# Two-layer relational graph convolution with mean aggregation, residual and layer normalisation

A Trainium2 kernel in raw Bass, and a series of changes to it. Each change is traced through the code, then its result is given.

For each relation but one, sync loads weight halves into `w_raw`, ACT and DVE split them into a high and a low part, and PE multiplies the node features by them into the `prod` banks. ACT copies each of these products to `y_stage`, and sync stores it to the DRAM tensor `y`. The gpsimd engine then gathers rows of `y` by `bucket_index` into a ring of slots, where out-of-range indices leave a slot's row untouched. ACT and DVE split each gathered tile into a high and a low part, PE sums it by target node with one-hot matrices into `agg`, and DVE adds the sums to `acc`. All five engines run their own instruction streams, and only explicit semaphore counts order them across the two layers.

## The inputs

The reference program's inputs, by name, type and shape:

~~~text
x: float32 [1250, 768]
src: int32 [21250]
dst: int32 [21250]
edge_type_8: int32 [21250]
L0_gnn_W1: float32 [8, 768, 768]
L0_gnn_root1: float32 [768, 768]
L0_gnn_b1: float32 [768]
L0_gnn_W2: float32 [8, 768, 768]
L0_gnn_root2: float32 [768, 768]
L0_gnn_b2: float32 [768]
~~~

## The kernel

This version passes the check below. Parts that the changes do not touch are left out, as marked.

~~~python
import math
from contextlib import ExitStack
from itertools import islice
import concourse.bass as bass
from concourse import mybir
def rgcn_residual_layernorm(nc, x, src, dst, etype, w_all, b1, b2, out):
    f32, f32r, bf16, i32 = mybir.dt.float32, mybir.dt.float32r, mybir.dt.bfloat16, mybir.dt.int32
    f16 = mybir.dt.float16
    ALU, ACT, AX = mybir.AluOpType, mybir.ActivationFunctionType, mybir.AxisListType
    N, D = x.shape
    E = src.shape[0]
    Q = w_all.shape[0]
    R = Q // 2 - 1
    P = 128
    K = D // P
    HALF = D // 2
    T = -(-N // P)
    NT = -(-N // T)
    ROWS = [min(NT, N - t * NT) for t in range(T)]
    LOG_P = P.bit_length() - 1
    EP = max(p for p in range(1, P + 1) if E % p == 0)
    EJ = E // EP
    NB = R * T
    SEG = 2 * T
    MEAN_EDGES = NT * E / N / R
    FULL = int(MEAN_EDGES // P)
    OVER = 2
    BLOCKS = FULL + OVER
    assert FULL == 2 and R == 8
    DIV_SHIFT = 17
    DIV = -(-2 ** DIV_SHIFT // NT)
    assert all(d * DIV >> DIV_SHIFT == d // NT for d in range(N)) and N * DIV < 2 ** 24
    SPILL = -(-E // P)
    SLOTS = BLOCKS * P
    NOWHERE = 1 << 20
    TILES = [FULL] * (R - 2) + [FULL + 1, FULL + OVER]
    PLAIN = FULL * T
    BEHIND = [sum(TILES[:g]) * T for g in range(R + 1)]
    LAYER = BEHIND[R]
    THIRD = R * PLAIN
    OVERS = THIRD + T
    NSPLIT = 4
    EARLY = 3
    SOONER = 6
    NRAW = 5
    NWIDE = NRAW + 2
    AHEAD = 2
    EVEN, PARTS = 112, 2
    assert min(ROWS) > EVEN
    assert PLAIN % NSPLIT == 0 and all(n * T % NRAW == 0 for n in TILES)
    STEPS = 2 * T
    BANKS = 4
    CJ = 10
    CHUNKS = EJ // CJ
    ROOT1 = R - 1
    TABLE_END = R // 2
    TABLE_AT = 2 * STEPS + 10
# ... lines 58 to 61 left out
    WARM = 12
    EPS = 1e-5
    assert T % 2 == 0 and STEPS % BANKS == 0 and EJ % CJ == 0 and CHUNKS < STEPS and R == 8 and T == 10
    ctx = ExitStack()
    with ctx:
        def sb(name, shape, dt=f32):
            return ctx.enter_context(nc.sbuf_tensor(name, shape, dt))
        def sem(name):
            return ctx.enter_context(nc.semaphore(name))
        y = nc.dram_tensor("y", (R * N, D), f32).ap()
        inv_table = nc.dram_tensor("inv_table", (P * NB, 1), f32).ap()
        table = nc.dram_tensor("spill_table", (P * SPILL, 2), i32).ap()
# ... lines 74 to 113 left out
        base = -(-top // 32) * 32
        def at(name, shape, dt, offset):
            return nc.alloc_sbuf_tensor_at(name, shape, dt, offset=base + offset * 4)
        A0, G0, X0 = 0, T * D, (T + NRAW + 2 * NSPLIT) * D
# ... lines 118 to 126 left out
        EF = A0 + max(-(-SEG * EJ * 3 // 16) * 8, CJ * SLOTS)
# ... lines 128 to 132 left out
        K0 = G0 + NB * EJ // 2
        KEYED = T * 3 + NB * 2
        keyed = at("keyed", [EP, 2, CJ, KEYED], f16, K0)
        key_hot = at("key_hot", [EP, 2, CJ, NB], bf16, K0 + -(-CJ * KEYED // 8) * 8)
        assert K0 + CJ * (KEYED + NB) + 8 <= X0
        edge_i = at("edge_i", [EP, 4, EJ], i32, K0)
        spill_i = at("spill_i", [EP, 4, EJ], i32, A0)
        dst_hot = at("dst_hot", [EP, 2, CJ, P], bf16, X0)
        assert 2 * CJ * P * 2 <= 2 * D * 4
        prod = ctx.enter_context(nc.psum_tensor("prod", [P, BANKS, 512], f32))
        agg = ctx.enter_context(nc.psum_tensor("agg", [P, 2, 2, 512], f32))
        def block_sums(b):
            return (agg[:, 0, 1, 0:2 * NB], agg[:, 1, 0, 0:2 * NB], agg[:, 1, 1, 0:3 * T],
                    agg[:, 1, 1, P:P + 5 * T])[b]
        def turned(n, hh, t):
            return agg[:, t % 2, hh, 0:HALF] if n == 0 else prod[:, hh, 0:HALF]
# ... lines 149 to 180 left out
        w_high_ready = sem("w_high_ready")
        w_low_ready = sem("w_low_ready")
        prod_done = sem("prod_done")
        y_staged = sem("y_staged")
        y_stored = [sem(f"y_stored{s}") for s in range(BANKS)]
        root_kept = sem("root_kept")
        raw_loaded = [sem(f"raw_loaded{s}") for s in range(NWIDE)]
        high_ready = sem("high_ready")
        low_ready = sem("low_ready")
        one_hot_ready = sem("one_hot_ready")
        tile_used = sem("tile_used")
        bucket_added = sem("bucket_added")
        residual_loaded = [sem(f"residual_loaded{t}") for t in range(T)]
# ... lines 194 to 212 left out
        spill_multiplied = [sem(f"spill_multiplied{l}") for l in range(2)]
        def unit(q, h):
            return 2 * q + h
        def parts_of(t):
            return slice(0, EVEN), slice(EVEN, ROWS[t])
        def behind(g):
            return LAYER * (g // R) + BEHIND[g % R] if isinstance(g, int) else PLAIN * (g - R) + LAYER
        def tiles(g):
            return TILES[g % R] if isinstance(g, int) else FULL
        def folded(g, b):
            return isinstance(g, int) and g % R >= R - 2 and b == tiles(g) - 1
        def scaled(g):
            return isinstance(g, int) and g % R == R - 1
        def first_of(g, t):
            if isinstance(g, int) and g == R - 2:
                return behind(g) + SOONER * TILES[R - 1] + tiles(g) * t
            if isinstance(g, int) and g == R - 1 and t < SOONER:
                return behind(R - 2) + tiles(g) * t
            return behind(g) + tiles(g) * t
        def tile_range(g, t):
            start = first_of(g, t) - behind(g) if isinstance(g, int) else tiles(g) * t
            return range(start, start + tiles(g))
        PAIRED = BEHIND[R - 2]
        def raw_slot(g, i):
            n = behind(g) + i if isinstance(g, int) else LAYER + i
            return n % NWIDE if n < PAIRED else (n - PAIRED) % NRAW
        def loads_of(slot, n):
            return sum(m % NWIDE == slot for m in range(min(n, PAIRED))) + \
                sum((m - PAIRED) % NRAW == slot for m in range(PAIRED, n))
        def loads_before(g, i):
            if isinstance(g, int):
                return loads_of(raw_slot(g, i), behind(g) + i)
            return (g - R) * (PLAIN // NRAW) + loads_of(raw_slot(g, i), LAYER + i)
        def freed_by(g, i):
            if not isinstance(g, int):
                return behind(g) + i - NRAW + 1
            n = behind(g) + i
            return 1 + max([m for m in range(n) if (m % NWIDE if m < PAIRED else (m - PAIRED) % NRAW) == raw_slot(g, i)],
                           default=-1)
        def raw_rows(slot):
            return raw[:, slot, :] if slot < NRAW else x_rows[:, slot - NRAW, :]
        def one_before(g, t):
            if g == R - 2 and t == 0:
                return R - 1, SOONER - 1
            if g == R - 1 and t == 0:
                return R - 3, T - 1
            if g == R - 1 and t == SOONER:
                return R - 2, T - 1
            return (g, t - 1) if t else (g - 1, T - 1)
        def order_of(g, t):
            if isinstance(g, int) and g == R - 2:
                return T * g + SOONER + t
            if isinstance(g, int) and g == R - 1 and t < SOONER:
                return T * (R - 2) + t
            return T * g + t
        def spill_tile(g):
            return SOONER if g < R else 0
        def split_slot(g, i):
            return (i + (behind(g) if isinstance(g, int) else LAYER)) % NSPLIT
        def column_of(r, t, b):
            return (r * T + t) * FULL + b if b < FULL else THIRD + t if isinstance(r, int) and r == 0 else \
                OVERS + t * OVER + b - FULL
        def stored_before(layer, r):
            return layer * (R - 1) + r - 1
        def two_relations(g, r):
            first = 2 if g == 0 else 0
            return lambda s: [("sum", g + n // T, r + n // T, n % T) for n in range(2 * T)
                              if s == first + (STEPS - 1 - first) * n // (2 * T - 1)]
        def pair_of(q):
            return two_relations(2 * (q - TABLE_END), 2 * (q - TABLE_END) + 1)
        def chunks_at(step):
            n = step - TABLE_AT
            return range(n * 2 // 3, min((n + 1) * 2 // 3, CHUNKS)) if n >= 0 else range(0)
        def one_relation(g, r):
            return lambda s: [("sum", g, r, t) for t in range(T) if s == 3 + (STEPS - 4) * t // (T - 1)]
        def sooner_sums(s):
            return [("sum", R - 1, R - 1, t) for t in range(SOONER) if s == 3 + (T - 4) * t // (SOONER - 1)]
        def averaging(g, n):
            def actions(s):
                todo = [("average", g, 0, s - T)] if s >= T else sooner_sums(s) if g < R else []
                if s > T:
                    todo.append(("turn", n, None, s - T - 1))
                return todo
            return actions
        def last_sums(s):
            return [("sum", R - 1, R - 1, t) for t in range(SOONER, T) if s == 4 + 3 * (t - SOONER)]
        def sums_behind(sums, s):
            return sum(len(sums(n)) for n in range(s))
        def completing(s):
            turn = [("turn", 1, None, T - 1)] if s == 0 else [("turn", 2, None, s - T - 1)] if s > T else []
            return last_sums(s) + turn
        def turning_x(s):
            return [("turn", 0, None, s + 2)] if s + 2 < T else []
        def last_turns(s):
            return [("turn", 2, None, T - 1)] if s == 0 else []
        def finishing(s):
            turn = [("turn", 3, None, T - 1)] if s == 0 else []
            return turn + [("sum", 2 * R - 1, R - 1, t) for t in finished(s)]
        SPILL_STEP = (2, 0)
        LEAD = 2
# ... lines 313 to 319 left out
        def last_parts(t):
            return [s for s in range(STEPS) if last_part(s)[1] == t]
        def last_pair(t):
            return (prod[:, 2:4, 0:HALF], agg[:, 0, :, 0:HALF], agg[:, 1, :, 0:HALF], prod[:, 0:2, 0:HALF])[t % 4]
        def finished(s):
            return [t for t in range(T) if last_parts(t)[1] == s]
        def banks(shift, turning=False):
            return lambda s: 2 + s % 2 if turning and s >= T else (s + shift) % BANKS
        block = ctx.enter_context(nc.Block())
        @block.sync
        def _(sp):
            def load_unit(q, h):
                u = unit(q, h)
                if not (isinstance(q, int) and u == 0):
                    sp.wait_ge(w_high_ready, u)
                    sp.wait_ge(w_low_ready, u)
                of = ([r - 1 + (r > R // 2) for r in range(1, R)] + [R // 2, R] +
                      list(range(R + 2, 2 * R + 1)) + [R + 1, Q - 1])
                m = of[q] if isinstance(q, int) else q + 1
                w = w_all[bass.ds(m, 1), :, h * HALF:(h + 1) * HALF].rearrange("o (k p) n -> p (o k) n", p=P)
                sp.dma_start(w_raw[:], w).then_inc(w_loaded, 16)
            def store_y(yc, r, s):
                h, t = divmod(s, T)
                sp.wait_ge(y_staged, STEPS * yc + s + 1)
                for rows in parts_of(t):
                    sp.dma_start(y[bass.ds(r * N + t * NT + rows.start, rows.stop - rows.start),
                                   h * HALF:(h + 1) * HALF],
                                 y_stage[rows, s % BANKS, :]).then_inc(y_stored[s % BANKS], 16)
            def relation(q, yc, r):
                for s in range(STEPS):
                    store_y(yc, r, s)
                    if isinstance(q, int) and q == TABLE_END and s == 3:
                        sp.wait_ge(flags_counted, 1)
                        sp.dma_start(inv_table.rearrange("(p k) o -> p (k o)", p=P), inv_count[:])\
                            .then_inc(inv_stored, 16)
                    if s == 8:
                        load_unit(q + 1, 0)
                    if s == 14:
                        load_unit(q + 1, 1)
            def load_x(t):
                if t >= 2:
                    sp.wait_ge(transposed, 2 * (t - 1))
                for rows in parts_of(t):
                    sp.dma_start(x_rows[rows, t % 2, :],
                                 x[t * NT + rows.start:t * NT + rows.stop, :]).then_inc(x_loaded[t % 2], 16)
            first = w_all[0:1, :, 0:HALF].rearrange("o (k p) n -> p (o k) n", p=P)
            sp.dma_start(w_raw[:, 0:K // 2], first[:, 0:K // 2]).then_inc(first_loaded, 16)
            sp.wait_ge(x_cleared, 1)
            load_x(0)
            sp.dma_start(w_raw[:, K // 2:K], first[:, K // 2:K]).then_inc(w_loaded, 16)
            sp.wait_ge(x_cleared, 2)
            load_x(1)
            for n, a in enumerate((dst, etype, src)):
                sp.dma_start(edge_i[:, n, :], a.rearrange("(p j) -> p j", p=EP)).then_inc(keys_loaded, 16)
            load_x(2)
            load_x(3)
            load_unit(0, 1)
            for s in range(STEPS):
# ... lines 378 to 385 left out
                if s == 12:
                    sp.wait_ge(consts_set, 1)
                    sp.dma_start(table.rearrange("(p c) w -> p (c w)", p=P),
                                 spilled_edges[:].rearrange("p c w -> p (c w)")).then_inc(table_cleared, 16)
                if s == 14:
                    load_unit(1, 1)
                if s == STEPS - 1:
                    sp.dma_start(y[0:N, :], x).then_inc(x_copied, 16)
            for q in range(1, ROOT1):
                relation(q, q, q + 1)
                if q == TABLE_END:
                    sp.wait_ge(bucket_added, 2 + T)
                    sp.dma_start(bias[:], b2.rearrange("(o n) -> o n", o=1).to_broadcast([P, D]))\
                        .then_inc(bias_loaded, 16)
            load_unit(MEAN1, 0)
            load_unit(MEAN1, 1)
            load_unit(MEAN1 + 1, 0)
            load_unit(MEAN1 + 1, 1)
            for t in range(T):
                sp.wait_ge(relu_done, t + 1)
                for rows in parts_of(t):
                    sp.dma_start(y[t * NT + rows.start:t * NT + rows.stop, :], acc[rows, t, :]).then_inc(h_stored, 16)
            for s in range(STEPS):
                store_y(R - 1, 1, s)
                if s == 8:
                    load_unit(MEAN1 + 2, 0)
                if s == 14:
                    load_unit(MEAN1 + 2, 1)
            with sp.Fori(2, R - 1) as r:
                relation(r + MEAN1, stored_before(1, r), r)
            relation(ROOT2 - 1, stored_before(1, R - 1), R - 1)
            load_unit(MEAN2, 0)
            load_unit(MEAN2, 1)
            for t in range(T):
                sp.wait_ge(*((normed, t + 1) if t < T - 1 else (last_normed, 1)))
                for rows in parts_of(t):
                    sp.dma_start(out[t * NT + rows.start:t * NT + rows.stop, :], acc[rows, t, :])\
                        .then_inc(out_stored, 16)
            sp.wait_ge(out_stored, 16 * PARTS * T)
        @block.gpsimd
        def _(pool):
            steps = [0]
            def link(ins):
                steps[0] += 1
                ins.then_inc(pool_step, 1)
                pool.wait_ge(pool_step, steps[0])
# ... lines 432 to 449 left out
            def wait_y(layer, r):
                for s in range(BANKS):
                    pool.wait_ge(y_stored[s], 16 * PARTS * (STEPS // BANKS) * (stored_before(layer, r) + 1))
            def gather_tile(g, r, t, b, written):
                i = tile_range(g, t)[b]
                at_column = column_of(r, t, b)
                slot = raw_slot(g, i)
                pool.wait_ge(low_ready, NRAW + freed_by(g, i))
                pool.indirect_dma_start(raw_rows(slot), None, y[0:written * N, :],
                                        bass.IndirectOffsetOnAxis(
                                            ap=bucket_index[:, at_column:at_column + 1], axis=0),
                                        bounds_check=row_limit, oob_is_err=False)\
                    .then_inc(raw_loaded[slot], 16)
            def load_scale(i):
                pool.indirect_dma_start(scale[:, i:i + 1], None, inv_table,
                                        bass.IndirectOffsetOnAxis(
                                            ap=scale_index[:].rearrange("p t b -> p (t b)")[:, i:i + 1], axis=0),
                                        bounds_check=inv_limit, oob_is_err=False).then_inc(scale_loaded, 16)
            def gather_relation(g, r, written=R, lookups=None, start=0, stop=T):
                for t in range(start, stop):
                    for b in range(tiles(g)):
# ... lines 471 to 473 left out
            def list_spilled():
                pool.wait_ge(table_cleared, 16)
                for j in range(EJ):
                    pool.indirect_dma_start(table, bass.IndirectOffsetOnAxis(ap=position[:, j:j + 1], axis=0),
                                            payload[:, j, :], None,
                                            bounds_check=spill_limit, oob_is_err=False).then_inc(scattered, 16)
                pool.wait_ge(scattered, 16 * EJ)
                pool.dma_start(spilled_edges[:].rearrange("p c w -> p (c w)"),
                               table.rearrange("(p c) w -> p (c w)", p=P)).then_inc(spill_listed, 16)
                pool.wait_ge(spill_listed, 16)
            def gather_spilled(layer, g):
                pool.wait_ge(positions_ready, 1)
                n = pool.value_load(spill_n[0:1, 0:1], min_val=0, max_val=SPILL)
                with pool.If(n > 0):
                    if layer == 0:
                        list_spilled()
                    pool.wait_ge(low_ready, NRAW + first_of(g, spill_tile(g)))
                    wait_y(layer, R - 1)
                    with pool.Fori(0, n) as i:
# ... lines 493 to 500 left out
                                                bounds_check=row_limit, oob_is_err=False)\
                            .then_inc(spill_loaded[layer], 16)
                    pool.wait_ge(spill_added[layer], NB * n + 1)
                pool.end_ifs()
            pool.wait_ge(chunk_counted, CHUNKS)
            link(pool.memset(raw[:], 0.0))
            link(pool.memset(x_rows[:], 0.0))
            pool.wait_ge(indexed, 1)
            for r in range(1, R - 1):
                wait_y(0, r)
                if r == 3:
                    pool.wait_ge(scale_indexed, 1)
                    pool.wait_ge(inv_stored, 16)
# ... lines 514 to 520 left out
            def load_residual(t):
                pool.dma_start(acc[0:ROWS[t], t, :], x[t * NT:t * NT + ROWS[t], :]).then_inc(residual_loaded[t], 16)
# ... lines 523 to 540 left out
        def _(act):
            def high_of_unit(q, h):
                u = unit(q, h)
                act.wait_ge(w_loaded, 16 * (u + 1))
                if not (isinstance(q, int) and q == 0):
                    act.wait_ge(prod_done, T * (u - 1))
                act.activation(w_high[:, h], w_raw[:], ACT.Copy).then_inc(w_high_ready, 1)
            def high_of_tile(g, i, column):
                slot = raw_slot(g, i)
                act.wait_ge(raw_loaded[slot], 16 * (loads_before(g, i) + 1))
                act.wait_ge(tile_used, behind(g) + i + 1)
                if scaled(g):
                    act.wait_ge(scale_loaded, 16 * T * BLOCKS)
                    act.activation(g_high[:, split_slot(g, i), :], raw_rows(slot), ACT.Copy, scale=scale[:, column:column + 1])\
                        .then_inc(high_ready, 1)
                else:
                    act.activation(g_high[:, split_slot(g, i), :], raw_rows(slot), ACT.Copy).then_inc(high_ready, 1)
            def bucket(g, t):
                for b, i in enumerate(tile_range(g, t)):
                    high_of_tile(g, i, tiles(g) * t + b)
            def high_of_turn(n, t):
                for hh in range(2):
                    u = 2 * T * n + 2 * t + hh
                    act.wait_ge(transposed, u + 1)
                    act.activation(h_high[:, 3 * hh:3 * hh + 3, t * P:(t + 1) * P],
                                   turned(n, hh, t).rearrange("p (k n) -> p k n", n=P), ACT.Copy)\
                        .then_inc(h_high_ready, 1)
            def relu(t):
                act.wait_ge(bucket_added, 2 + order_of(R - 1, t) + 1)
                act.wait_ge(root_kept, STEPS + T + t + 1)
                act.activation(acc[:, t, :], acc[:, t, :], ACT.Relu).then_inc(relu_done, 1)
            def average(g, t):
# ... lines 573 to 577 left out
                act.activation(x_rows[:, t % 2, :].rearrange("p (c n) -> p c n", c=2), agg[:, t % 2, :, 0:HALF],
                               ACT.Copy, scale=inv_count[:, t:t + 1]).then_inc(bucket_added, 1)
            def stage_y(yc, k, s, bank):
                act.wait_ge(prod_done, k + 1)
                if not (isinstance(yc, int) and yc == 0 and s < BANKS):
                    act.wait_ge(y_stored[s % BANKS], 16 * PARTS * ((STEPS // BANKS) * yc + s // BANKS))
                act.activation(y_stage[:, s % BANKS, :], prod[:, bank, 0:HALF], ACT.Copy)\
                    .then_inc(y_staged, 1)
            def matrix(q, yc, bank, actions=lambda s: [], more=True, spilled=None, ahead=False, high_at=1, after=None):
                cut = SPILL_STEP[spilled[0]] if spilled else -1
                order = [(s, a) for s in range(STEPS) for a in actions(s) if a[0] != "turn"]
                ready = n = 0
                for s in range(STEPS):
                    sums = sum(a[0] != "turn" for a in actions(s))
                    turns = [a for a in actions(s) if a[0] == "turn"]
                    n += sums
                    if not ahead or ready == 0:
                        for m in range(ready, n):
                            bucket(order[m][1][1], order[m][1][3])
                        ready = n
                    for _, turn, _, t in turns:
                        if turn == 2:
                            relu(t)
                    if yc is not None:
                        stage_y(yc, STEPS * q + s, s, bank(s))
                    if ahead and sums:
                        last = min(n + 1, len(order))
                        last -= last > n and s <= cut < order[n][0]
                        for m in range(ready, last):
                            bucket(order[m][1][1], order[m][1][3])
                        ready = last
                    for _, turn, _, t in turns:
                        high_of_turn(turn, t)
                    for what, g, _, t in actions(s):
                        if what == "average":
                            average(g, t)
                    if s == high_at:
                        high_of_unit(q, 1)
                    if s == 11 and more:
                        high_of_unit(q + 1, 0)
                    if s == cut:
                        high_spilled(*spilled)
                    if after:
                        after(s)
            def high_spilled(layer, g):
                act.wait_ge(positions_ready, 1)
                n = act.value_load(spill_n[0:1, 0:1], min_val=0, max_val=SPILL)
                with act.If(n > 0):
                    act.wait_ge(tile_used, NSPLIT + first_of(g, spill_tile(g)))
                    with act.Fori(0, n) as i:
                        act.wait_ge(spill_loaded[layer], i * 16 + 16)
                        act.activation(g_high[:, 0, :], raw[:, 0, :], ACT.Copy).then_inc(spill_high[layer], 1)
                        for t in range(T):
                            act.wait_ge(spill_turned[layer], i * T + t + 1)
                            act.activation(g_high[:, 1, :].rearrange("p (c n) -> p c n", c=2),
                                           prod[:, 0:2, 0:HALF], ACT.Copy).then_inc(spill_turned_high[layer], 1)
                act.end_ifs()
            act.wait_ge(first_loaded, 16)
            act.activation(w_high[:, 0, 0:K // 2], w_raw[:, 0:K // 2], ACT.Copy).then_inc(first_high, 1)
            high_of_turn(0, 0)
            act.wait_ge(w_loaded, 16)
            act.activation(w_high[:, 0, K // 2:K], w_raw[:, K // 2:K], ACT.Copy).then_inc(w_high_ready, 1)
            high_of_turn(0, 1)
            matrix(0, 0, banks(0), turning_x)
            matrix(1, 1, banks(0))
            matrix(2, 2, banks(0))
            matrix(3, 3, banks(0))
            for q in range(TABLE_END, ROOT1):
                matrix(q, q, banks(0), pair_of(q))
            matrix(ROOT1, None, None, averaging(R - 2, 1), ahead=True, high_at=4)
            matrix(MEAN1, None, None, completing, spilled=(0, R - 1), ahead=True, high_at=0)
            matrix(MEAN1 + 1, R - 1, banks(2), last_turns)
            with act.Fori(2, R) as r:
                matrix(r + MEAN1, stored_before(1, r), banks(2), one_relation(r + R - 2, None))
            matrix(ROOT2, None, None, averaging(2 * R - 2, 3), ahead=True, high_at=4)
            def deviation(t):
                act.wait_ge(var_ready, t + 1)
                act.activation(std[:, t % 2, 0:1], moments[:, t % 2, 1:2], ACT.Sqrt, bias=eps[:]).then_inc(std_ready, 1)
            def norm(t):
                act.wait_ge(norm_ready, t + 1)
                act.activation(acc[:, t, :], acc[:, t, :], ACT.Identity, bias=shift[:, t % 2, :],
                               scale=std[:, t % 2, 1:2]).then_inc(normed, 1)
            last = 2 * R - 1
            high_of_unit(MEAN2, 1)
# ... lines 662 to 671 left out
        def _(pe):
            def transpose_half(rows, hh, bank):
                for k in range(3):
                    c = 3 * hh + k
                    mm = pe.transpose(bank[:, k * P:(k + 1) * P], rows[:, c * P:(c + 1) * P], identity[:])
                mm.then_inc(transposed, 1)
            def product(q, h, t, to, open_ended=False):
                n = K * 3
                for k in range(K):
# ... lines 681 to 686 left out
            def unit_ready(q, h):
                pe.wait_ge(w_high_ready, unit(q, h) + 1)
                pe.wait_ge(w_low_ready, unit(q, h) + 1)
            def last_step(s):
                h, t = last_part(s)
# ... lines 692 to 701 left out
                elif h == 0:
                    pe.wait_ge(bucket_added, 2 + T * (2 * R - 1) + t - 3)
                product(MEAN2, h, t, last_pair(t)[:, h, :], open_ended=True).then_inc(prod_done, 1)
            def step(q, s, bank, free):
                h, t = divmod(s, T)
                if t == 0:
                    unit_ready(q, h)
                for wait in free:
                    pe.wait_ge(*wait)
                product(q, h, t, prod[:, bank, 0:HALF]).then_inc(prod_done, 1)
            def bucket(g, t, onto=None):
                par = t % 2
                if onto is None:
                    pe.wait_ge(bucket_added, order_of(g, t) + 1)
                to = agg[:, par, :, 0:HALF] if onto is None else onto
                pe.wait_ge(one_hot_ready, order_of(g, t) + 1)
                for b, i in enumerate(tile_range(g, t)):
                    pe.wait_ge(low_ready, NRAW + behind(g) + i + 1)
                    parts = (g_high,) if folded(g, b) else (g_high, g_low)
                    for part in parts:
                        for c in range(2):
                            mm = pe.matmul(to[:, c, :], one_hot[:, par, b, :],
                                           part[:, split_slot(g, i), c * HALF:(c + 1) * HALF],
                                           start=(onto is None and b == 0 and part is g_high),
                                           stop=(b == tiles(g) - 1 and part is parts[-1]), skip_group_check=True)
                    mm.then_inc(tile_used, 1)
            def sum_rows():
                pe.wait_ge(rows_counted, 1)
                pe.matmul(agg[:, 1, 0, 0:NB], before[0:EP, :], small_bf[0:EP, 1, :], start=True, stop=True)\
                    .then_inc(rows_summed, 1)
            def sum_overs():
                pe.wait_ge(overs_counted, 1)
                pe.matmul(agg[:, 1, 0, 0:T], before[0:EP, :], small_bf[0:EP, 1, 0:T], start=True, stop=True)\
                    .then_inc(overs_summed, 1)
            def sum_flags():
                pe.wait_ge(flags_counted, 1)
                pe.matmul(agg[:, 1, 0, 0:1], before[0:EP, :], small_bf[0:EP, 2, 0:1], start=True, stop=True)
                pe.matmul(agg[:, 1, 1, 0:1], ones[0:EP, :], small_bf[0:EP, 2, 0:1], start=True, stop=True)\
                    .then_inc(flags_summed, 1)
# ... lines 741 to 799 left out
            def staged(yc, turning=False):
                def free(s):
                    if isinstance(yc, int) and yc == 0 and s < BANKS:
                        return []
                    return [(y_staged, STEPS * yc + s + 1 - (2 if turning and s >= T else BANKS))]
                return free
# ... lines 806 to 814 left out
            def rooted(base, staged_behind):
                return lambda s: [(y_staged, STEPS * staged_behind - BANKS + s + 1) if s < BANKS else
                                  (root_kept, base + s + 1 - (2 if s >= T else BANKS))]
# ... lines 818 to 829 left out
            def table_chunks(q):
                def after(s):
                    for c in chunks_at(q * STEPS + s):
                        table_chunk(c)
                return after
            def matrix(q, bank, free, actions=lambda s: [], spilled=None, middle=None, after=None):
                for s in range(STEPS):
                    if middle and s == middle[0]:
                        middle[1]()
                    if bank is None:
                        last_step(s)
                    else:
                        step(q, s, bank(s), free(s))
                    if after:
                        after(s)
                    for what, a, _, t in actions(s):
                        if what == "turn":
                            turn(a, t)
                        else:
                            bucket(a, t, last_pair(t) if bank is None else None)
                    if spilled and s == SPILL_STEP[spilled[0]]:
                        sum_spilled(*spilled)
# ... lines 852 to 854 left out
            def warm(n):
                for i in range(n):
                    pe.transpose(prod[:, BANKS - 1, 0:P], identity[:], identity[:])
# ... lines 858 to 879 left out
        def _(dve):
            steps = [0]
            def link(ins):
                steps[0] += 1
                ins.then_inc(dve_step, 1)
                dve.wait_ge(dve_step, steps[0])
            def low_of_unit(u, h=None, part=slice(0, K)):
                dve.wait_ge(w_high_ready, u + 1)
                h = h if h is not None else u % 2
                ins = dve.tensor_tensor(w_low[:, h, part], w_raw[:, part], w_high[:, h, part].bitcast(f32),
                                        ALU.subtract)
                if part.stop == K:
                    ins.then_inc(w_low_ready, 1)
            def low_of_half(u, t, psum):
                k = 3 * (u % 2)
# ... lines 895 to 897 left out
                dve.wait_ge(h_high_ready, u + 1)
                dve.tensor_tensor(low, psum, high, ALU.subtract).then_inc(h_low_ready, 1)
            def keep(k, t, h, bank):
                dve.wait_ge(prod_done, k + 1)
                a = acc[:, t, h * HALF:(h + 1) * HALF]
                dve.tensor_tensor(a, prod[:, bank, 0:HALF], a, ALU.add).then_inc(root_kept, 1)
            def mark(g, r, t):
                par = t % 2
                if not isinstance(g, int):
                    dve.wait_ge(tile_used, NSPLIT + behind(g) + FULL * (t - 1))
                elif (g, t) != (0, 0):
                    dve.wait_ge(tile_used, NSPLIT + first_of(*one_before(g, t)))
                for b in range(tiles(g)):
                    ins = dve.tensor_scalar(one_hot[:, par, b, :], column[:],
                                            dst_local[:, bass.ds(column_of(r, t, b), 1)], None, ALU.is_equal)
                ins.then_inc(one_hot_ready, 1)
            def cut_low(g, t):
                for b, i in enumerate(tile_range(g, t)):
                    dve.wait_ge(high_ready, behind(g) + i + 1)
                    p, low = (P // 2, g_high) if folded(g, b) else (0, g_low)
                    rows, high = raw_rows(raw_slot(g, i))[p:P], g_high[p:P, split_slot(g, i), :].bitcast(f32)
                    if scaled(g):
                        at_scale = tiles(g) * t + b
                        ins = dve.scalar_tensor_tensor(low[p:P, split_slot(g, i), :], rows,
                                                       scale[p:P, at_scale:at_scale + 1], high,
                                                       ALU.mult, ALU.subtract)
                    else:
                        ins = dve.tensor_tensor(low[p:P, split_slot(g, i), :], rows, high, ALU.subtract)
                    ins.then_inc(low_ready, 1)
            def prepare(g, r, t):
                mark(g, r, t)
                cut_low(g, t)
# ... lines 930 to 940 left out
            def added(g, t):
                dve.wait_ge(bucket_added, 2 + order_of(g, t) + 1)
            def low_of_turn(n, t):
                for hh in range(2):
                    u = 2 * T * n + 2 * t + hh
                    low_of_half(u, t, turned(n, hh, t))
            def matrix(q, actions, keep_step=None, more=True, spilled=None, after=None,
                       low_at=((2, 0, K), (12, 0, K))):
                cut = SPILL_STEP[spilled[0]] if spilled else -1
                order = [(s, a[1:]) for s in range(STEPS) for a in actions(s) if a[0] != "turn"]
                ready = n = 0
                def prepare_next():
                    prepare(*order[n][1])
                    return n + 1
                for s in range(STEPS):
                    if keep_step and not spilled and s == max(0, order[0][0] - EARLY):
                        ready = prepare_next()
                    if keep_step:
                        keep_step(s)
                    for what, *a in actions(s):
                        if what == "turn":
                            low_of_turn(a[0], a[2])
                            continue
                        ahead = n + 1 < len(order) and not (s <= cut < order[n + 1][0])
                        for m in range(ready, n + 1 + ahead):
                            prepare(*order[m][1])
                        ready = n + 1 + ahead
                        n += 1
                        if what == "sum":
                            if keep_step:
                                dve.wait_ge(root_kept, (STEPS if q == MEAN1 else 0) + s + 1)
                            add(*a)
                    for at, first, stop in low_at:
                        if s == at and s < T:
                            low_of_unit(unit(q, 1), 1, slice(first, stop))
                        elif s == at and more:
                            low_of_unit(unit(q + 1, 0), 0, slice(first, stop))
                    if s == cut:
                        add_spilled(*spilled)
                        ready = prepare_next()
                    if after:
                        after(s)
# ... lines 983 to 1045 left out
            INT = [edge_i[:, n, :] for n in range(4)]
# ... lines 1047 to 1058 left out
            PIECE = NB // 5
            def find_keys(b):
                link(dve.tensor_tensor(is_key[:, b:b + PIECE, :], key_bf[:].unsqueeze(1).to_broadcast([EP, PIECE, EJ]),
                                       small_bf[0:EP, 0, b:b + PIECE].unsqueeze(2).to_broadcast([EP, PIECE, EJ]),
                                       ALU.is_equal))
            def count_keys(b):
                link(dve.tensor_reduce(small[0:EP, 0, b:b + PIECE], is_key[:, b:b + PIECE, :], axis=AX.X, op=ALU.add))
# ... lines 1066 to 1199 left out
            dve.nop().then_inc(indexed, 1)
            dve.nop().then_inc(low_ready, NRAW)
            link(dve.tensor_scalar(inv_count[:], agg[:, 0, 0, 0:NB], 1.0, None, ALU.max))
            link(dve.reciprocal(inv_count[:], inv_count[:]))
# ... lines 1204 to 1214 left out
            link(ins)
            dve.tensor_scalar(scale_index[:], at_scale, 0.0, None, ALU.max).then_inc(scale_indexed, 1)
            dve.nop().then_inc(flags_counted, 1)
            dve.wait_ge(flags_summed, 1)
# ... lines 1219 to 1224 left out
            SP = [spill_i[:, n, :] for n in range(4)]
# ... lines 1226 to 1237 left out
            def keep_root1(s):
                dve.wait_ge(bucket_added, 2 + T * (R - 2) + sums_behind(sooner_sums, min(s, T)))
                keep(STEPS * ROOT1 + s, s % T, s // T, banks(0, True)(s))
            in_parts = ((4, 0, K // 2), (7, K // 2, K), (13, 0, K // 2), (16, K // 2, K))
# ... lines 1242 to 1244 left out
            def keep_mean1(s):
                dve.wait_ge(bucket_added, 2 + T * (R - 1) + SOONER + sums_behind(last_sums, s))
                keep(STEPS * MEAN1 + s, s % T, s // T, banks(2, True)(s))
            matrix(MEAN1, completing, keep_mean1, spilled=(0, R - 1), low_at=((1, 0, K), (13, 0, K // 2), (16, K // 2, K)))
            matrix(MEAN1 + 1, last_turns)
            dve.wait_ge(x_biased, T)
            with dve.Fori(2, R) as r:
                matrix(r + MEAN1, one_relation(r + R - 2, r - 1), low_at=((5, 0, K), (12, 0, K)))
            def keep_root2(s):
                dve.wait_ge(bucket_added, 2 + T * (2 * R - 2))
                keep(STEPS * ROOT2 + s, s % T, s // T, banks(2, True)(s))
            matrix(ROOT2, averaging(2 * R - 2, 3), keep_root2, low_at=in_parts)
            def scale_of(t):
                dve.wait_ge(std_ready, t + 1)
                link(dve.reciprocal(std[:, t % 2, 1:2], std[:, t % 2, 0:1]))
                dve.tensor_scalar(shift[:, t % 2, :], moments[:, t % 2, 0:1], std[:, t % 2, 1:2], -1.0,
                                  ALU.mult, ALU.mult).then_inc(norm_ready, 1)
            def moments_of(t):
                dve.wait_ge(bucket_added, 2 + T * (2 * R - 1) + t + 1)
                dve.bn_stats(stats[:, t % 2, 0, :], acc[:, t, 0:HALF])
                link(dve.bn_stats(stats[:, t % 2, 1, :], acc[:, t, HALF:D]))
                dve.bn_aggr(moments[:, t % 2, :], stats[:, t % 2].rearrange("p c s -> p (c s)")).then_inc(var_ready, 1)
# ... lines 1267 to 1285 left out
def kernel(x, src, dst, edge_type_8, L0_gnn_W1, L0_gnn_root1, L0_gnn_b1, L0_gnn_W2, L0_gnn_root2, L0_gnn_b2):
# ... lines 1287 to 1296 left out
    args = [nc.dram_tensor(k, v.shape, mybir.dt.from_np(v.dtype), kind="ExternalInput").ap()
            for k, v in arrays.items()]
    out = nc.dram_tensor("out", x.shape, mybir.dt.float32, kind="ExternalOutput").ap()
# ... lines 1300 to 1303 left out
~~~

## The check

Each version is built for the chip and then run in the instruction-level simulator with its race detector on. The run must end, and the outputs must be finite and agree with the reference within bounds. A version can fail by a data race (a PSUM bank conflict among them), a semaphore race, a deadlock, NaN or inf, wrong values, a read of memory that it has not written, or a refusal by the build. The simulator fills memory that was never written with NaN and refuses most reads of bytes that still belong to an earlier tile.

## Change 1, to the kernel above

~~~diff
--- before.py
+++ after.py
@@ -459,7 +459,7 @@
                                         bass.IndirectOffsetOnAxis(
                                             ap=bucket_index[:, at_column:at_column + 1], axis=0),
                                         bounds_check=row_limit, oob_is_err=False)\
-                    .then_inc(raw_loaded[slot], 16)
+                    .then_inc(raw_loaded[i % NRAW], 16)
             def load_scale(i):
                 pool.indirect_dma_start(scale[:, i:i + 1], None, inv_table,
                                         bass.IndirectOffsetOnAxis(
~~~

The change makes `gather_tile` signal each gather's completion on `raw_loaded[i % NRAW]` instead of `raw_loaded[slot]`, while the destination stays `raw_rows(slot)`. Two things are to be checked: whether each `raw_loaded[slot]` reaches the count that `high_of_tile` awaits from `loads_before`, and whether that count is reached only once the gather into `raw_rows(slot)` has landed.

`raw_slot` puts tile n, for n below `PAIRED` = 120, into slot n % 7, and `loads_before` counts per slot. `gather_tile` now signals index i % 5. Of the first 120 tiles, 17 go to slot 5 (5, 12, up to 117), but `i % NRAW` yields only 0 to 4. `raw_loaded[5]` and `raw_loaded[6]` therefore never move, and the wait of `high_of_tile` for tile 5, `raw_loaded[5]` at 16, cannot be met.

Tile 0 lands in slot 0 and signals `raw_loaded[0]`. Tile 5 lands in slot 5, `x_rows[:, 0, :]`, and signals `raw_loaded[0]` too. For both `freed_by` is 0, so both await only `low_ready` >= 5, which `dve.nop().then_inc(low_ready, NRAW)` supplies, and both can be in flight together.

ACT's first gather wait is `raw_loaded[0]` >= 16, for tile 0. The DMA page of the Trainium skill says a DMA's engines post their increments separately, so two DMAs sharing a semaphore can fill one count between them. Tile 5 can thus release ACT before `raw[:, 0, :]` has landed. ACT meets this semaphore race at tile 0, ahead of the dead wait at tile 5.

Verdict: it fails with a semaphore race.

Result: the version failed with a semaphore race.

~~~text
SemaphoreRace: Activation (I-2633) waits for semaphore $142 raw_loaded0 >= 16, which can be met by Pool (I-1157) (incremented it to 16) and also by Pool (I-1167) (incremented it to 32): on hardware the wait may pass after either.
~~~

## Change 2, to the kernel above

~~~diff
--- before.py
+++ after.py
@@ -325,19 +325,20 @@
             return [t for t in range(T) if last_parts(t)[1] == s]
         def banks(shift, turning=False):
             return lambda s: 2 + s % 2 if turning and s >= T else (s + shift) % BANKS
+        def weights_of(q, h):
+            of = ([r - 1 + (r > R // 2) for r in range(1, R)] + [R // 2, R] +
+                  list(range(R + 2, 2 * R + 1)) + [R + 1, Q - 1])
+            m = of[q] if isinstance(q, int) else q + 1
+            return w_all[bass.ds(m, 1), :, h * HALF:(h + 1) * HALF].rearrange("o (k p) n -> p (o k) n", p=P)
         block = ctx.enter_context(nc.Block())
         @block.sync
         def _(sp):
             def load_unit(q, h):
                 u = unit(q, h)
-                if not (isinstance(q, int) and u == 0):
+                if u > 0:
                     sp.wait_ge(w_high_ready, u)
                     sp.wait_ge(w_low_ready, u)
-                of = ([r - 1 + (r > R // 2) for r in range(1, R)] + [R // 2, R] +
-                      list(range(R + 2, 2 * R + 1)) + [R + 1, Q - 1])
-                m = of[q] if isinstance(q, int) else q + 1
-                w = w_all[bass.ds(m, 1), :, h * HALF:(h + 1) * HALF].rearrange("o (k p) n -> p (o k) n", p=P)
-                sp.dma_start(w_raw[:], w).then_inc(w_loaded, 16)
+                sp.dma_start(w_raw[:], weights_of(q, h)).then_inc(w_loaded, 16)
             def store_y(yc, r, s):
                 h, t = divmod(s, T)
                 sp.wait_ge(y_staged, STEPS * yc + s + 1)
@@ -352,10 +353,6 @@
                         sp.wait_ge(flags_counted, 1)
                         sp.dma_start(inv_table.rearrange("(p k) o -> p (k o)", p=P), inv_count[:])\
                             .then_inc(inv_stored, 16)
-                    if s == 8:
-                        load_unit(q + 1, 0)
-                    if s == 14:
-                        load_unit(q + 1, 1)
             def load_x(t):
                 if t >= 2:
                     sp.wait_ge(transposed, 2 * (t - 1))
@@ -397,25 +394,15 @@
                     sp.wait_ge(bucket_added, 2 + T)
                     sp.dma_start(bias[:], b2.rearrange("(o n) -> o n", o=1).to_broadcast([P, D]))\
                         .then_inc(bias_loaded, 16)
-            load_unit(MEAN1, 0)
-            load_unit(MEAN1, 1)
-            load_unit(MEAN1 + 1, 0)
-            load_unit(MEAN1 + 1, 1)
             for t in range(T):
                 sp.wait_ge(relu_done, t + 1)
                 for rows in parts_of(t):
                     sp.dma_start(y[t * NT + rows.start:t * NT + rows.stop, :], acc[rows, t, :]).then_inc(h_stored, 16)
             for s in range(STEPS):
                 store_y(R - 1, 1, s)
-                if s == 8:
-                    load_unit(MEAN1 + 2, 0)
-                if s == 14:
-                    load_unit(MEAN1 + 2, 1)
             with sp.Fori(2, R - 1) as r:
                 relation(r + MEAN1, stored_before(1, r), r)
             relation(ROOT2 - 1, stored_before(1, R - 1), R - 1)
-            load_unit(MEAN2, 0)
-            load_unit(MEAN2, 1)
             for t in range(T):
                 sp.wait_ge(*((normed, t + 1) if t < T - 1 else (last_normed, 1)))
                 for rows in parts_of(t):
@@ -545,6 +532,11 @@
                 if not (isinstance(q, int) and q == 0):
                     act.wait_ge(prod_done, T * (u - 1))
                 act.activation(w_high[:, h], w_raw[:], ACT.Copy).then_inc(w_high_ready, 1)
+            def load_unit(q, h):
+                u = unit(q, h)
+                act.wait_ge(w_high_ready, u)
+                act.wait_ge(w_low_ready, u)
+                act.dma_start(w_raw[:], weights_of(q, h)).then_inc(w_loaded, 16)
             def high_of_tile(g, i, column):
                 slot = raw_slot(g, i)
                 act.wait_ge(raw_loaded[slot], 16 * (loads_before(g, i) + 1))
@@ -583,7 +575,7 @@
                     act.wait_ge(y_stored[s % BANKS], 16 * PARTS * ((STEPS // BANKS) * yc + s // BANKS))
                 act.activation(y_stage[:, s % BANKS, :], prod[:, bank, 0:HALF], ACT.Copy)\
                     .then_inc(y_staged, 1)
-            def matrix(q, yc, bank, actions=lambda s: [], more=True, spilled=None, ahead=False, high_at=1, after=None):
+            def matrix(q, yc, bank, actions=lambda s: [], more=True, spilled=None, ahead=False, high_at=1, load_at=(8, 14)):
                 cut = SPILL_STEP[spilled[0]] if spilled else -1
                 order = [(s, a) for s in range(STEPS) for a in actions(s) if a[0] != "turn"]
                 ready = n = 0
@@ -617,8 +609,8 @@
                         high_of_unit(q + 1, 0)
                     if s == cut:
                         high_spilled(*spilled)
-                    if after:
-                        after(s)
+                    if s in load_at:
+                        load_unit(q + 1, load_at.index(s))
             def high_spilled(layer, g):
                 act.wait_ge(positions_ready, 1)
                 n = act.value_load(spill_n[0:1, 0:1], min_val=0, max_val=SPILL)
@@ -638,18 +630,18 @@
             act.wait_ge(w_loaded, 16)
             act.activation(w_high[:, 0, K // 2:K], w_raw[:, K // 2:K], ACT.Copy).then_inc(w_high_ready, 1)
             high_of_turn(0, 1)
-            matrix(0, 0, banks(0), turning_x)
-            matrix(1, 1, banks(0))
-            matrix(2, 2, banks(0))
-            matrix(3, 3, banks(0))
+            matrix(0, 0, banks(0), turning_x, load_at=())
+            matrix(1, 1, banks(0), load_at=(9, 17))
+            matrix(2, 2, banks(0), load_at=(8, 16))
+            matrix(3, 3, banks(0), load_at=(10, 17))
             for q in range(TABLE_END, ROOT1):
-                matrix(q, q, banks(0), pair_of(q))
-            matrix(ROOT1, None, None, averaging(R - 2, 1), ahead=True, high_at=4)
-            matrix(MEAN1, None, None, completing, spilled=(0, R - 1), ahead=True, high_at=0)
+                matrix(q, q, banks(0), pair_of(q), load_at=(8, 17))
+            matrix(ROOT1, None, None, averaging(R - 2, 1), ahead=True, high_at=4, load_at=(8, 17))
+            matrix(MEAN1, None, None, completing, spilled=(0, R - 1), ahead=True, high_at=0, load_at=(8, 17))
             matrix(MEAN1 + 1, R - 1, banks(2), last_turns)
             with act.Fori(2, R) as r:
                 matrix(r + MEAN1, stored_before(1, r), banks(2), one_relation(r + R - 2, None))
-            matrix(ROOT2, None, None, averaging(2 * R - 2, 3), ahead=True, high_at=4)
+            matrix(ROOT2, None, None, averaging(2 * R - 2, 3), ahead=True, high_at=4, load_at=(8, 17))
             def deviation(t):
                 act.wait_ge(var_ready, t + 1)
                 act.activation(std[:, t % 2, 0:1], moments[:, t % 2, 1:2], ACT.Sqrt, bias=eps[:]).then_inc(std_ready, 1)
~~~

The change moves the weight loads after the first units from the sync queue to the ACT queue, inside `matrix` at steps set by `load_at`. Two things are to be checked: whether the `w_low_ready` count that ACT's `load_unit` awaits is reachable without work ACT issues later, and whether both queues together load every unit into `w_raw` once and in the order `w_loaded` counts.

On ACT, `matrix(ROOT2, ...)` has `load_at=(8, 17)`, so step 8 issues `load_unit` for unit 34, which awaits `w_low_ready` >= 34. The 34th increment is DVE's for unit 33, from the entry `(7, K // 2, K)` of `in_parts`, handled late in DVE's step 7. `averaging(2 * R - 2, 3)` has its first action at step 10, so with `EARLY` = 3 DVE runs `prepare_next()` at the top of step 7. There `cut_low(14, 0)` awaits `high_ready` >= 311, since `behind(14)` is 310. ACT raises that count in `bucket(14, 0)`, which it reaches at step 10, where `n` first becomes 1. ACT sits at step 8 with `w_low_ready` at 33, DVE sits at step 7 with `high_ready` at 310, and each needs the other's later instruction: a deadlock.

ACT's `matrix(q)` loads units 2q + 2 and 2q + 3 for q = 1 to 16, once each and in order. Inside `act.Fori(2, R)`, r = 7 loads units 32 and 33 with a `q` that is no int, so `weights_of` picks slice 17 where `of[16]` is 9. Those wrong weights would show only in outputs, and the run stops first.

Verdict: it deadlocks.

Result: the version deadlocked.

~~~text
DeadlockException: Deadlock detected!
simulate(): machine quiescent with 8 timeline(s) still parked — deadlock:
  Core 0: ACT waits for DVE, DVE waits for ACT.
  The program has branches, so an instruction said to be still to come may never run.
  Core 0: ACT is stuck at I-3999 (DMACopy, kernel.py:539): w_low_ready (Sem134) is 33 and must be >= 34. DVE I-15155 (TensorTensor, kernel.py:881) would add 1, but comes 5 instructions after I-15146, where DVE is stuck; 2 more instructions would add to it.
  Core 0: DVE is stuck at I-15146 (TensorTensor, kernel.py:917): high_ready (Sem149) is 310 and must be >= 311. ACT I-4002 (Activation, kernel.py:549) would add 1, but comes 2 instructions after I-3999, where ACT is stuck; 69 more instructions would add to it.
[cut]
~~~

## Change 3, to the kernel above

~~~diff
--- before.py
+++ after.py
@@ -504,7 +504,6 @@
                 pool.end_ifs()
             pool.wait_ge(chunk_counted, CHUNKS)
             link(pool.memset(raw[:], 0.0))
-            link(pool.memset(x_rows[:], 0.0))
             pool.wait_ge(indexed, 1)
             for r in range(1, R - 1):
                 wait_y(0, r)
~~~

The change removes the gpsimd `memset` of `x_rows` that preceded the gathers. Two things are to be checked: whether every `x_rows` row that a gather skips as out of bounds already holds written, finite data that may be read there, and whether the gathers into `x_rows` remain ordered behind the last accesses to `dst_hot`, placed at `X0`.

Slots 5 and 6 are `x_rows[:, 0, :]` and `x_rows[:, 1, :]`, used only by tiles below `PAIRED` = 120, 17 loads each. From a slot's second load on, a skipped row can keep an earlier gather's row with or without the `memset`. The passing kernel's values are right all the same, so skipped rows must get zero weight in `one_hot` and need only be finite. What changes is a row that no gather has filled yet, from tiles 5 and 6 on. `load_x` filled `x_rows` behind `x_cleared`, and the transposes it awaits through `transposed` read `rows[:, c * P:(c + 1) * P]`: 128 partitions, 6 blocks of 128 columns, whose results ACT reads in `high_of_turn` without a NaN in the passing kernel. `dst_hot` over those bytes is a bf16 one-hot. An fp32 word takes its exponent from its upper bf16, so any pair is finite. `at` places buffers at fixed offsets, outside any tile pool.

`pool.wait_ge(chunk_counted, CHUNKS)` stays. In the passing kernel the `memset` overwrote these bytes behind that wait without a race. The gathers follow the same wait on the same queue, and ACT reads a slot only after `raw_loaded[slot]`. `link` takes its target from its own counter, so `pool_step` stays consistent.

Verdict: it passes the check.

Result: the version passed the check.
